# A change to a kernel

A Trainium2 kernel in raw Bass. Each change is traced through the code before it is run; then its result is given, and at the end why.

## The inputs

From the reference program:

~~~python
kernel_name = 'mk_flamingo_gated_d2_seqx_r8_715ac1'
~~~

The reference program's inputs, by name, type and shape:

~~~text
x: float32 [8, 128, 256]
ctx_2048: float32 [8, 128, 256]
g_xattn: float32 [2]
g_ffn: float32 [2]
L0_xattn_Wq: float32 [256, 256]
L0_xattn_bq: float32 [256]
L0_xattn_Wk: float32 [256, 256]
L0_xattn_bk: float32 [256]
L0_xattn_Wv: float32 [256, 256]
L0_xattn_bv: float32 [256]
L0_xattn_Wo: float32 [256, 256]
L0_xattn_bo: float32 [256]
L0_ffn_router_w: float32 [256, 8]
L0_ffn_gate_w: float32 [8, 256, 512]
L0_ffn_up_w: float32 [8, 256, 512]
L0_ffn_down_w: float32 [8, 512, 256]
L1_xattn_q_w: float32 [256, 256]
L1_xattn_q_b: float32 [256]
L1_xattn_k_w: float32 [256, 256]
L1_xattn_k_b: float32 [256]
L1_xattn_v_w: float32 [256, 256]
L1_xattn_v_b: float32 [256]
L1_xattn_k_img_w: float32 [256, 256]
L1_xattn_k_img_b: float32 [256]
L1_xattn_v_img_w: float32 [256, 256]
L1_xattn_v_img_b: float32 [256]
L1_xattn_o_w: float32 [256, 256]
L1_xattn_o_b: float32 [256]
L1_xattn_norm_q_w: float32 [256]
L1_xattn_norm_k_w: float32 [256]
L1_xattn_norm_k_img_w: float32 [256]
L1_ffn_ln1_w: float32 [256]
L1_ffn_ln2_w: float32 [256]
L1_ffn_wq: float32 [256, 2048]
L1_ffn_wk: float32 [256, 2048]
L1_ffn_wv: float32 [256, 2048]
L1_ffn_wo: float32 [2048, 256]
L1_ffn_gate_w: float32 [16, 256]
L1_ffn_eg_w: float32 [16, 176, 256]
L1_ffn_eu_w: float32 [16, 176, 256]
L1_ffn_ed_w: float32 [16, 256, 176]
L1_ffn_sg_w: float32 [352, 256]
L1_ffn_su_w: float32 [352, 256]
L1_ffn_sd_w: float32 [256, 352]
~~~

## The kernel

This version passes the check below. Parts that the changes do not touch are left out, as marked.

~~~python
from contextlib import ExitStack
import concourse.bass as bass
from concourse import mybir
F32 = mybir.dt.float32
F32R = mybir.dt.float32r
BF16 = mybir.dt.bfloat16
ALU = mybir.AluOpType
ACT = mybir.ActivationFunctionType
AX = mybir.AxisListType
B, S, D = 8, 128, 256
P = 128
T = B * S
C = D // P
XH, XD = 16, 16
AH, AD = 16, 128
# ... lines 16 to 22 left out
CTX = 4
# ... lines 24 to 40 left out
def after(eng, sem, n):
    if isinstance(n, int) and n <= 0:
        return
    eng.wait_ge(sem, n)
def build(nc, ctx_d, x_d, wx_d, vec_d, col_d, gate_d, rw0_d, rw1_d, moe0_d, moe1_d, attn_d, attnv_d, out_d):
    stack = ExitStack()
    with stack:
# ... lines 48 to 52 left out
        X = sb("X", [P, B, D])
# ... lines 54 to 89 left out
        class Xb:
            def __init__(m, n, where):
                def buf(name, *shape):
                    return sb(f"x{n}_{name}", [P, *shape], where=where)
# ... lines 94 to 100 left out
                m.mx, m.rden, m.cx = buf("mx", XH), buf("rden", XH), buf("cx", XH, XD)
# ... lines 102 to 149 left out
        araw = [sb(f"araw{i}", [P, 3 * D], where=l1) for i in range(2)]
        ah = [sb(f"ah{i}", [P, 3 * D], F32R, l1) for i in range(2)]
        al = [sb(f"al{i}", [P, 3 * D], F32R, l1) for i in range(2)]
        avraw = sb("avraw", [P, C, 2 * AD], where=l1)
        avh = sb("avh", [P, C, 2 * AD], F32R, l1)
        avl = sb("avl", [P, C, 2 * AD], F32R, l1)
# ... lines 156 to 176 left out
        qT_ = [sb(f"aqT{i}", [P, T], where=g) for i in range(2)]
        kT_ = [sb(f"akT{i}", [P, T], where=g) for i in range(2)]
# ... lines 179 to 202 left out
        dve_chain, pool_chain = sem("dve_chain"), sem("pool_chain")
        phase_end = sem("phase_end")
        class Xs:
            def __init__(s, n):
# ... lines 207 to 214 left out
                s.sub_done = sem(f"x{n}_sub_done")
# ... lines 216 to 269 left out
        aw_in = [sem("aw_in0"), sem("aw_in1")]
        av_in, av_split = sem("av_in"), sem("av_split")
        aw_split, ring_done, ring_act, ring_dve, ahi_done = (
            sem(k) for k in ("aw_split", "ring_done", "ring_act", "ring_dve", "ahi_done"))
        masked, aexp_done, norm_done, wo_done = (sem(k) for k in ("masked", "aexp_done", "norm_done", "wo_done"))
        block = stack.enter_context(nc.Block())
        def pool_wait(pool, sm_, n):
            after(pool, sm_, n)
            if not isinstance(n, int):
                pool.sem_inc(pool_turns, 1)
# ... lines 280 to 282 left out
        def fill(n, bank):
            for _ in range(n):
# ... lines 285 to 288 left out
            return nc.tensor.matmul(out, wl_, xh_, start=False, stop=last, **kw)
        def steps():
            return range(-3, B + 1)
        def has(b):
            return 0 <= b < B
        def first_turns(n):
            first = [("V", 0, "D")] if n == -1 else []
            early = [(name, 2, reader) for name, reader in (("K", "A"), ("V", "D")) if n == -1]
            late = [] if n == 0 else [("K", n + 2, "A")], [] if n in (-2, 0) else [("V", n + 2, "D")]
            def routed(*bs):
                return [("F", b, "A") for b in bs]
            last, end = n == B - 1, n == B
            return [*first, *(routed(0, 1) if last else []), ("cxT", n - 1, "A"), *((f"P{i}", n, "A") for i in range(4)),
                    *(routed(4) if end else []), ("O", n - 1, "D"), *late[0], ("oT", n, "A"), ("Q", n + 2, "A"), *late[1],
                    *(routed(2, 3) if last else []), ("cx", n, "D"), ("xT", n + 3, "A"), *early, *(routed(5, 6, 7) if end else [])]
        def second_turns(n):
            ins = {B - 4: [0], B - 3: [1], B - 2: [2], B - 1: [3]}.get(n, [])
            return [*([("Q2", 0, "D")] if n == -1 else []), ("Q", n + 2, "A"), ("cxT", n - 1, "A"), *((f"P{i}", n, "A") for i in range(4)),
                    ("xT", n + 3, "A"), *(("F", b, "D") for b in ins), ("O", n - 1, "D"), ("oT", n, "A"),
                    *([("Q2", n + 2, "D")] if n > -2 else []), ("cx", n, "D"),
                    *(("F", b, "D") for b in {B - 1: [4], B: [5, 6, 7]}.get(n, []))]
        def turns_of(L):
            return [turn for n in steps() for turn in (first_turns, second_turns)[L](n) if has(turn[1])]
        turns = [turns_of(L) for L in range(2)]
        turn_no = [{(name, b): k for k, (name, b, _) in enumerate(order)} for order in turns]
        reads_no = [{(name, b): sum(r == reader for _, _, r in order[:k + 1]) for k, (name, b, reader) in enumerate(order)} for order in turns]
        def turn_bank(L, name, b):
            return PS[:, 4 + turn_no[L][name, b] % 4, :]
        def head_product(pe, h, par, which, half, si, cs=range(C)):
            w, out = which * D, PS[:, si % 4, :]
            for c in cs:
                m = three(pe, out, ah[par][:, w + c * P:w + (c + 1) * P], al[par][:, w + c * P:w + (c + 1) * P],
                          tTh[:, c, half * HALF:(half + 1) * HALF], tTl[:, c, half * HALF:(half + 1) * HALF], c == 0, c == C - 1)
            if c == C - 1:
                m.then_inc(ring_done, 1)
        def value_product(pe, k, si, ts=range(2)):
            for t in ts:
                t0 = (2 * k + t) * S
                for c in range(C):
                    m = three(pe, PS[:, si % 4, t * 2 * AD:(t + 1) * 2 * AD], tTh[:, c, t0:t0 + S], tTl[:, c, t0:t0 + S],
                              avh[:, c, :], avl[:, c, :], c == 0, c == C - 1)
            if t == 1:
                m.then_inc(ring_done, 1)
        def router_product(b):
            for c in range(C):
                m = nc.tensor.matmul(PS[:, 2, b * E0:(b + 1) * E0], rT[:, c, b * S:(b + 1) * S], rw[:, c, 0:E0], start=(c == 0), stop=(c == C - 1))
            return m
        def xattn_pe(pe, L):
            s, m_ = xs[L], xbs[L]
            half_of = {"K": (0, 0), "VQ"[1 - L]: (0, D), "VQ"[L]: (1, 0), "O": (1, D)}
# ... lines 339 to 341 left out
            def read(name, b):
                reader = turns[L][turn_no[L][name, b]][2]
                pe.wait_ge(s.act_free if reader == "A" else s.dve_free, reads_no[L][name, b])
            def bank(name, b):
                k = turn_no[L][name, b]
                if k >= 4:
                    read(*turns[L][k - 4][:2])
                return turn_bank(L, name, b)
            def rows_to_columns(name, b, src):
                out = bank(name, b)
                for c in range(C):
                    m = nc.tensor.transpose(out[:, c * P:(c + 1) * P], src[:, c * P:(c + 1) * P], ident[:, :])
# ... lines 354 to 357 left out
            def columns(name, b, src):
                out = bank(name, b)
                for o in range(C):
                    for c in range(C):
                        m = nc.tensor.matmul(out[:, o * P:(o + 1) * P], weights(name, c, o * P, (o + 1) * P), src[:, c, :], start=(c == 0), stop=(c == C - 1))
                m.then_inc(s.turn_done, 1)
            def rows(name, b, src):
                out = bank(name, b)
                for c in range(C):
                    m = nc.tensor.matmul(out[:, 0:D], src[:, c, :], weights(name, c, 0, D), start=(c == 0), stop=(c == C - 1))
                m.then_inc(s.turn_done, 1)
            def keys(b):
                pe.wait_ge(s.ctx_in[b % CTX], 16 * (b // CTX + 1))
                if b == 0:
                    pe.wait_ge(wx_in[0][0], 16)
                columns("K", b, m_.cT[b % CTX])
# ... lines 374 to 382 left out
            def scores(b):
# ... lines 384 to 386 left out
                after(pe, s.sub_done, 2 * b)
# ... lines 388 to 400 left out
            def values(b):
                read("P3", b)
                if L == 0:
                    read("V", b)
                out = bank("oT", b)
                for h in range(XH):
                    r0, k = 32 * (h % 4), h // 4
                    v = m_.v17[:, b % 3, h, :] if L == 0 else V1[:, b, h, :]
                    place = 4 * (h % HT // 2) + 2 * (h // HT) + h % 2
                    m = nc.tensor.matmul(out[r0:r0 + XD + 1, k * S:(k + 1) * S], v, m_.probT[:, place, :], start=True, stop=True)
                m.then_inc(s.turn_done, 1)
            def values_back(b):
                read("oT", b)
                out = bank("cx", b)
# ... lines 415 to 417 left out
            def values_columns(b):
                read("cx", b)
                rows_to_columns("cxT", b, m_.cx[:, :, :].rearrange("p h d -> p (h d)"))
            def output(b):
                read("cxT", b)
                rows("O", b, m_.cxT)
# ... lines 424 to 438 left out
            if L == 0:
# ... lines 440 to 442 left out
                for n in steps():
# ... lines 444 to 462 left out
                    if has(n + 2) and n != 0:
                        keys(n + 2)
                    if has(n):
                        values(n)
# ... lines 467 to 475 left out
                    if last:
                        pe.wait_ge(late_in, 48)
                        pe.wait_ge(s.sub_done, 2 * B)
# ... lines 479 to 482 left out
                        router(3)
                        routed_turn(6)
                        for b in range(4, 7):
                            router(b)
                        routed_turn(7)
                    if has(n + 3):
                        normed(n + 3)
                    if n == -1:
                        keys(2)
                        rows("V", 2, m_.cT[2])
                return
            pe.wait_ge(Es.kv_free, 2 * B)
            pe.wait_ge(Es.kt_free, B)
            fill(4, 7)
            for n in steps():
                if has(n + 1):
                    scores(n + 1)
                if n == -1:
                    query_squares(0)
                if has(n + 2):
                    queries(n + 2)
# ... lines 504 to 511 stand in the diff
                if has(n + 3):
                    normed(n + 3)
                if B - 4 <= n < B:
                    input_turn(n - B + 4)
                if has(n - 1):
                    output(n - 1)
                if has(n):
                    values(n)
# ... lines 520 to 540 stand in the diff
            s, m_ = xs[L], xbs[L]
            def turn(name, b):
                act.wait_ge(s.turn_done, turn_no[L][name, b] + 1)
                return turn_bank(L, name, b)
            def copy(name, b, dst, n):
                nc.scalar.activation(dst, turn(name, b)[:, 0:n], ACT.Copy).then_inc(s.act_free, 1)
            def columns(name, b, dst):
                copy(name, b, dst[:, :, :].rearrange("p c s -> p (c s)"), D)
            def keys(b):
                k = turn("K", b)
                for c in range(C):
                    for odd in range(2):
                        m = nc.scalar.activation(m_.k2T[b % 2][:, c, odd, :], k[:, c * P:(c + 1) * P], ACT.Identity,
                                                 bias=masked_bk[:, c, odd:odd + 1], scale=pair_rows[:, odd:odd + 1])
                m.then_inc(s.act_free, 1)
            def queries(b):
                q = turn("Q", b)
                for c in range(C):
                    part = q[:, c * P:(c + 1) * P]
                    if L:
                        nc.scalar.activation(m_.sq[:, c, :], part, ACT.Square, bias=col("bq1", c))
                        m = nc.scalar.activation(m_.qT[b % 2][:, c, :], part, ACT.Identity, bias=scaled_bq[:, c:c + 1], scale=col("nq1", c))
# ... lines 563 to 565 left out
            def exps(b, g):
                act.wait_ge(s.sub_done, 2 * b + g + 1)
# ... lines 568 to 571 left out
            def pt(b, i):
                copy(f"P{i}", b, m_.probT[:, 4 * i:4 * i + 4, :].rearrange("p t s -> p (t s)"), 4 * S)
# ... lines 574 to 582 left out
            def value_rows_back(n):
                copy("oT", n, m_.oT[:, :, :].rearrange("p k s -> p (k s)"), 4 * S)
            def routed(b):
                nc.scalar.activation(rT[:, :, b * S:(b + 1) * S], turn("F", b)[:, 0:D].rearrange("p (c s) -> p c s", c=C), ACT.Copy).then_inc(s.act_free, 1)
            if L == 0:
                for n in steps():
# ... lines 589 to 600 left out
                    if n == -1:
                        keys(1)
# ... lines 603 to 605 left out
                    if has(n + 2) and n not in (-1, 0):
                        keys(n + 2)
# ... lines 608 to 614 left out
                    if n == -1:
                        columns("xT", 2, m_.xT)
                        keys(2)
# ... lines 618 to 644 left out
        def mean_square(src, tmp, dst):
            return nc.vector.tensor_tensor_reduce(out=tmp, in0=src, in1=src, scale=1.0 / D, scalar=RMS_EPS, op0=ALU.mult, op1=ALU.add, accum_out=dst)
# ... lines 647 to 653 left out
        def power(pool, norm, b0=0):
            use = [(n, a) for n, a, _ in POWERS].index((norm, b0))
# ... lines 656 to 658 left out
        def powered(dve, norm, b0=0):
            dve.wait_ge(rstd_done, 1 + [(n, a) for n, a, _ in POWERS].index((norm, b0)))
# ... lines 661 to 670 left out
        def input_rows(eng, b):
            eng.wait_ge(in_power_done, 1 + [b0 <= b < b1 for b0, b1 in INPUTS].index(True))
            eng_ = nc.gpsimd if b < MOST else nc.vector
            eng_.tensor_scalar(FX[:, b, :], X[:, b, :], mv[:, b, 0:1], in_rstd[:, b:b + 1], ALU.subtract, ALU.mult).then_inc(n_done if b < MOST else n_last, 1)
        def input_high(act, b):
            act.wait_ge(xs[1].turn_done, turn_no[1]["F", b] + 1)
# ... lines 677 to 679 left out
        def input_low(dve, b):
            dve.wait_ge(thi_done, b + 1)
            for c in range(C):
                m = nc.vector.scalar_tensor_tensor(out=tTl[:, c, b * S:(b + 1) * S], in0=turn_bank(1, "F", b)[:, c * P:(c + 1) * P], scalar=col("ln1", c),
                                                   in1=tTh[:, c, b * S:(b + 1) * S].bitcast(F32), op0=ALU.mult, op1=ALU.subtract)
# ... lines 685 to 690 left out
        def ln_scale(out, src, b, eng=None):
            return (eng or nc.vector).tensor_scalar(out, src, mv[:, b, 0:1], rstd[:, b:b + 1], ALU.subtract, ALU.mult)
        def xattn_dve(dve, L, ch, rest_of_rows=None):
            s, m_ = xs[L], xbs[L]
            def turn(name, b):
                dve.wait_ge(s.turn_done, turn_no[L][name, b] + 1)
                return turn_bank(L, name, b)
            def values(b):
                nc.vector.tensor_tensor(m_.v17[:, b % 3, :, 0:XD], turn("V", b)[:, 0:D].rearrange("p (h d) -> p h d", d=XD),
                                        vec("bv0").rearrange("p (h d) -> p h d", d=XD), ALU.add).then_inc(s.dve_free, 1)
            def softmax(b, g):
# ... lines 702 to 705 left out
                nc.vector.tensor_tensor(m_.prob[b % 2][:, 8 * g:8 * g + 8, :], sc, m8.unsqueeze(2).broadcast_to([P, 8, S]), ALU.subtract).then_inc(s.sub_done, 1)
            def normalise(b):
                o = turn("cx", b).rearrange("p (h d) -> p h d", d=32)
                ch.link(nc.vector.reciprocal(m_.rden[:, :].unsqueeze(2), o[:, :, XD:XD + 1]))
                nc.vector.tensor_tensor(m_.cx[:, :, :], o[:, :, 0:XD], m_.rden[:, :].unsqueeze(2).broadcast_to([P, XH, XD]), ALU.mult).then_inc(s.dve_free, 1)
            def query_mean(b):
                nc.vector.tensor_scalar(q_mean[:, b:b + 1], turn("Q2", b)[:, 0:1], XD / D, XD * RMS_EPS, ALU.mult, ALU.add).then_inc(s.dve_free, 1)
            def output(b):
                o = turn("O", b)
                dve.wait_ge(s.res_done, b + 1)
                nc.vector.scalar_tensor_tensor(out=X[:, b, :], in0=o[:, 0:D], scalar=tg[:, L:L + 1], in1=X[:, b, :], op0=ALU.mult, op1=ALU.add).then_inc(s.dve_free, 1)
                dve.wait_ge(s.dve_free, reads_no[L]["O", b])
                stats = nc.vector.bn_stats(st[:, b, :], X[:, b, :])
                if L and b + 1 in [b1 for _, b1 in INPUTS]:
                    ch.link(stats)
                    input_moments(ch, [b1 for _, b1 in INPUTS].index(b + 1))
                elif L == 0 and b in (EARLY - 1, MOST - 1, MOST, B - 1):
# ... lines 723 to 726 left out
            if L == 0:
                for n in steps():
                    if has(n + 1):
                        softmax(n + 1, 0)
                    if n == -1:
                        values(0)
# ... lines 733 to 736 left out
                    if has(n + 2) and n not in (-2, 0):
                        values(n + 2)
                    if n == -1:
                        values(2)
                    if n == B - 2:
                        output(n - 1)
                    if n == B - 1:
                        moments(ch, MOST, MOST + 1)
                    if has(n):
                        normalise(n)
                    if n + EARLY in range(EARLY, B):
                        rest_of_rows(n + EARLY)
                    if n == MOST - 1:
                        moments(ch, 0, EARLY)
                    if n == MOST:
                        moments(ch, EARLY, MOST)
                    if n == B - 1:
                        routed_row(MOST)
                moments(ch, MOST + 1, B)
                routed_row(B - 1)
                return
            for n in steps():
                if has(n + 1):
                    softmax(n + 1, 0)
                if n == -1:
                    query_mean(0)
                if has(n + 1):
# ... lines 764 to 774 stand in the diff
                    input_low(dve, 5)
                    input_rows(dve, B - 1)
                    input_low(dve, 6)
# ... lines 778 to 784 stand in the diff
        def routing_constants():
            for e in range(E0):
                nc.gpsimd.memset(tile_starts[:, e:e + 1], float(e * P))
                if e:
                    nc.gpsimd.memset(upto[:, e, 0:e], float(P))
                nc.gpsimd.memset(upto[:, e, e:], 0.0)
            for j in range(SLOTS):
                nc.gpsimd.memset(tile_ids[:, j:j + 1], float(j))
            for e in range(E0):
                nc.gpsimd.memset(rank8[:, e:e + 1], float(E0 - e))
        def xattn_pool(pool, L):
            s, m_ = xs[L], xbs[L]
            def normed(b):
                if b >= 2:
                    pool.wait_ge(s.turn_done, turn_no[L]["xT", b - 2] + 1)
                powered(pool, *group(("ln1", "ln3")[L], b))
                ln_scale(m_.xn[b % 2][:, :], X[:, b, :], b, nc.gpsimd).then_inc(s.ln_done, 1)
            def residual(b):
                pool.wait_ge(s.bo_scaled, 1)
                pool.wait_ge(s.ln_done, b + 1)
                nc.gpsimd.tensor_tensor(X[:, b, :], X[:, b, :], vec(f"bo{L}"), ALU.add).then_inc(s.res_done, 1)
# ... lines 806 to 813 left out
            def queries(b):
                pool.wait_ge(s.dve_free, reads_no[L]["Q2", b])
# ... lines 816 to 823 left out
            if L:
                queries(0)
                queries(1)
            residual(0)
            for n in range(B):
                if not L and n + 3 in range(EARLY, B):
                    power(pool, "ln1", n + 3)
                if not L and n == 2:
                    routing_constants()
                if L and n == 1:
                    power(pool, "ln3", EARLY)
                if n + 3 < B:
                    normed(n + 3)
                if L and n + 2 < B:
                    masked_keys(n + 2)
                    queries(n + 2)
                if n + 1 < B:
                    residual(n + 1)
                if not L and n in (EARLY, MOST):
                    b0 = n // MOST * EARLY
                    power(pool, "ln2", b0)
# ... lines 845 to 850 stand in the diff
                    input_rows(pool, n - 3)
                if L and n == 5:
                    input_rows(pool, 2)
                    input_rows(pool, 3)
        def xattn_sp(sp):
            s = xs[0]
            def load(b):
                if b >= CTX:
                    sp.wait_ge(s.turn_done, turn_no[0]["V", b - CTX] + 1)
                sp.dma_start(xb0.cT[b % CTX][:, :, :], ctx_d[b]).then_inc(s.ctx_in[b % CTX], 16)
            def expert_weights(e):
                sp.dma_start(WE[:, e, :], moe0_d[e]).then_inc(Es.w_in, 16)
            def weights(i, half):
                sp.dma_start(WX[i][:, half, :, :], wx_d[i, half]).then_inc(wx_in[i][half], 16)
            def rows(part):
                b0, b1 = X_PARTS[part]
                sp.dma_start(X[:, b0:b1, :], x_d[b0:b1].rearrange("b s d -> s b d")).then_inc(x_in[part], 16)
            rows(0)
            sp.dma_start(cols[:, :, :].rearrange("p a c -> p (a c)"), col_d).then_inc(col_in, 16)
            load(0)
            weights(0, 0)
# ... lines 872 to 902 left out
        def is_shared(j):
            return isinstance(j, int) and j < SJ
        def acc(half, c):
            return PS[:, 4 + 2 * half + c, :]
        def is_last_tile(j):
            return isinstance(j, int) and j == J1 - 1
# ... lines 909 to 913 left out
        def moe_pe(pe):
# ... lines 915 to 960 left out
            def down(u, half, par, split):
                pe.wait_ge(s.w_split, split)
# ... lines 963 to 972 left out
            def down_in_rows(u, half, par, split):
                pe.wait_ge(s.w_split, split)
# ... lines 975 to 980 left out
            def tile(j, par, cnt):
                pe.wait_ge(s.w_split, 4 * j + 2)
                for half in range(2):
# ... lines 984 to 992 left out
                    elif half:
                        down(u - 1, 0, par, 4 * j + 4)
                    elif not is_first(j):
                        down(u - 1, 1, 1 - par, 4 * j)
                if isinstance(j, int) and j == SJ - 2:
# ... lines 998 to 1004 left out
        def moe_act(act):
# ... lines 1006 to 1016 left out
            def tile(j, par, cnt):
# ... lines 1018 to 1035 left out
                if isinstance(j, int) and j == SJ - 2:
# ... lines 1037 to 1040 left out
        def moe_dve(dve, ch):
# ... lines 1042 to 1059 left out
            def logits():
# ... lines 1061 to 1064 left out
                v.tensor_tensor(lg[:, :, :].rearrange("p (g k) e -> p g k e", k=2), scores, most.unsqueeze(3).broadcast_to([P, 4, 2, E1]), ALU.subtract).then_inc(s.lg_out, 1)
# ... lines 1066 to 1085 left out
            for half in range(2):
                dve.wait_ge(wo_done, AH + half)
                for k, c in enumerate((1, 0)):
# ... lines 1089 to 1102 left out
            for u, steps_ in enumerate(((logits,), (probabilities, largest), (chosen, weights), (), (), ())):
# ... lines 1104 to 1109 left out
        def moe_pool(pool):
            s = f1
            def split(j, par, a0, a1, k):
                nc.gpsimd.tensor_copy(wh[par][:, a0:a1], wraw[par][:, a0:a1]).then_inc(s.w_split, 1)
                pool_wait(pool, s.w_split, 4 * j + k + 1)
                nc.gpsimd.tensor_tensor(wl[par][:, a0:a1], wraw[par][:, a0:a1], wh[par][:, a0:a1].bitcast(F32), ALU.subtract).then_inc(s.w_split, 1)
            def tile(j, par, cnt):
                pool_wait(pool, s.w_in[par], 16 * cnt + 16)
                early = isinstance(j, int) and j < 2
                if not early:
                    pool_wait(pool, s.u_done, 2 * j - 2)
                split(j, par, 0, 2 * D, 0)
                if not early:
                    pool_wait(pool, s.d_done, 2 * j - 2)
                split(j, par, 2 * D, 3 * D, 2)
# ... lines 1125 to 1162 left out
        def is_last(j):
            return isinstance(j, int) and j == SLOTS - 1
        def is_first(j):
            return isinstance(j, int) and j == 0
        def is_second(j):
            return isinstance(j, int) and j == 1
        def tile_rows(d, j):
            return d.rearrange("(j p) n -> j p n", p=P)[bass.ds(j, 1), :, :].rearrange("a p n -> (a p) n")
        def ffn_pe(pe):
            s = Es
            pe.wait_ge(xs[0].act_free, reads_no[0]["F", B - 1])
            router_product(B - 1).then_inc(s.lg_done, 1)
            def keys_values(i):
                b = KEYS[i]
                after(pe, s.kv_free, 2 * i - 4 if i < MOST else 0)
                for c in range(C):
                    src = xb0.cT[b % CTX][:, c, :] if i < CTX else rT[:, c, b * S:(b + 1) * S]
                    m = nc.tensor.matmul(kv_bank(i), src, WX[1][:, 0, c, :], start=(c == 0), stop=(c == C - 1))
# ... lines 1181 to 1268 left out
        def low_weights(eng, e, mat, c, done):
            eng.tensor_tensor(wgl[mat][:, c, :], expert_columns(e, mat, c), wgh[mat][:, c, :].bitcast(F32), ALU.subtract).then_inc(done, 1)
# ... lines 1271 to 1436 left out
        def ffn_pool(pool):
# ... lines 1438 to 1444 left out
            def low_parts(j):
                e = pool.value_load(ex[0:1, bass.ds(j, 1)], min_val=0, max_val=E0 - 1)
                pool_wait(pool, s.w_high, 4 * j + 2)
                low_weights(nc.gpsimd, e, 0, 1, s.w_low[1])
                pool_wait(pool, s.w_high, 4 * j + 3)
# ... lines 1450 to 1471 left out
        def ffn_sp(sp):
# ... lines 1473 to 1478 left out
            def tile(j, par, i):
                if not is_first(j) and not (isinstance(j, int) and j + 2 >= SLOTS):
# ... lines 1481 to 1494 left out
        PRE_RING, PER_RING, PRE_RA, PRE_RD, PER_R = 8, 12, 6, 2, 6
        LOOPS = (AH - 4) // 4
        def attn_pe(pe):
            def proj(h, par, which, half, si):
                head_product(pe, h, par, which, half, si)
            def values(k, si):
                value_product(pe, k, si)
            def pairs(lhs, rhs, half, si):
# ... lines 1503 to 1505 left out
                m.then_inc(ring_done, 1)
            def turn(h, half, si):
# ... lines 1508 to 1510 left out
                m.then_inc(ring_done, 1)
            def wo(h, par, last=False):
                pe.wait_ge(aw_split, 4 * h + 4)
                for half in range(2):
                    for c in range(C):
                        w0 = 2 * D + c * P
                        m = three(pe, acc(half, c), ah[par][:, w0:w0 + P], al[par][:, w0:w0 + P],
# ... lines 1518 to 1520 left out
            def head(h, place, pair, first=False):
                si, par, n = PRE_RING, place % 2, 1 - place % 2
                a, d = PRE_RA + PER_R * h, PRE_RD + PER_R * h
                pe.wait_ge(ring_act, a)
                pe.wait_ge(ring_dve, d if first else d - 2)
                pairs(qT_[par], kT_[par], 0, si)
                pe.wait_ge(aw_split, 4 * h + 6)
                proj(h + 1, n, 0, 0, si + 1)
                pe.wait_ge(ring_dve, d if first else d - 1)
                pairs(qT_[par], kT_[par], 1, si + 2)
                pe.wait_ge(ring_dve, d)
                proj(h + 1, n, 0, 1, si + 3)
                if not first:
                    wo(h - 1, n)
                pe.wait_ge(ring_dve, d + 1)
                proj(h + 1, n, 1, 0, si + 4)
                pe.wait_ge(ring_act, a + 1)
                proj(h + 1, n, 1, 1, si + 5)
                pe.wait_ge(ring_dve, d + 2)
                turn(h, 0, si + 6)
                pe.wait_ge(ring_act, a + 2)
                turn(h, 1, si + 7)
                if pair is not None:
                    pe.wait_ge(av_split, 2 * pair + 2)
                    for u in range(2):
                        pe.wait_ge(ring_dve, d + 3 + u)
                        values(2 * par + u, si + 8 + u)
                for half in range(2):
                    pe.wait_ge(ring_act, a + 3 + half)
                    if pair is None:
                        pe.wait_ge(ring_dve, d + 3 + half)
                    pairs(v4[:, place, :], pT, half, si + (8 if pair is None else 10) + half)
# ... lines 1553 to 1556 left out
                        nc.tensor.matmul(acc(b // 4, c)[:, b % 4 * S:(b % 4 + 1) * S], Z[:, b, c * P:(c + 1) * P], ident[:, :], start=False, stop=True, skip_group_check=True)
            def last_head(h, par):
                si, a, d = PRE_RING - 2, PRE_RA + PER_R * h - 2, PRE_RD + PER_R * h
                pe.wait_ge(ring_act, a)
                pe.wait_ge(ring_dve, d - 2)
                pairs(qT_[par], kT_[par], 0, si)
                pairs(qT_[par], kT_[par], 1, si + 1)
                pe.wait_ge(ring_dve, d)
                wo(h - 1, 1 - par)
                residual(0, 2)
                turn(h, 0, si + 2)
                residual(2, 4)
                turn(h, 1, si + 3)
                for half in range(2):
                    pe.wait_ge(ring_dve, d + 1 + half)
                    pe.wait_ge(ring_act, a + 1 + half)
                    pairs(v4[:, h % 4, :], pT, half, si + 4 + half)
                residual(4, B)
                pe.wait_ge(ring_dve, d + 4)
                wo(h, par, True)
            pe.wait_ge(ring_act, 1)
            pe.wait_ge(xs[1].dve_free, reads_no[1]["F", B - 1])
# ... lines 1579 to 1586 stand in the diff
            pe.wait_ge(xs[1].act_free, sum(r == "A" for _, _, r in turns[1]))
            open_acc()
            head(0, 0, 1, True)
            with pe.Fori(0, LOOPS) as i:
                for k in range(1, 5):
                    head(4 * i + k, k % 4, 2 * i + k // 2 + 1)
            head(AH - 3, 1, AH // 2 - 1)
            head(AH - 2, 2, None)
            last_head(AH - 1, 1)
        def attn_act(act):
            def copy(dst, half, r, si, done):
                act.wait_ge(ring_done, r + 1)
                nc.scalar.activation(dst[:, half * HALF:(half + 1) * HALF], PS[:, si % 4, :], ACT.Copy).then_inc(done, 1)
            def exps(h, half):
                act.wait_ge(masked, 2 * h + half + 1)
                for t in range(4):
                    b = 4 * half + t
                    nc.scalar.activation(sm[:, b, :], sm[:, b, :], ACT.Exp, bias=nmx[:, b:b + 1], scale=AD ** -0.5,
                                         accum_out=sums[:, b:b + 1]).then_inc(aexp_done, 1)
            def values(k, place, r, si):
                act.wait_ge(ring_done, r + 1)
                nc.scalar.activation(v4[:, place:place + 2, 2 * k * S:(2 * k + 2) * S].rearrange("p s (t d) -> p s t d", d=AD),
                                     PS[:, si % 4, :].rearrange("p (t s d) -> p s t d", s=2, d=AD), ACT.Copy).then_inc(ring_act, 1)
            def head(h, place, last=False, makes_values=True):
                par, n, late = place % 2, 1 - place % 2, 2 if last else 0
                r, si = PRE_RING + h * PER_RING - late, PRE_RING - late
                at, vt = (2, 4) if last else (6, 10 if makes_values else 8)
                for half in range(2):
                    exps(h, half)
                    if not last:
                        copy(qT_[n], half, r + 1 + 2 * half, si + 1 + 2 * half, ring_act)
                for half in range(2):
                    copy(pT, half, r + at + half, si + at + half, ring_act)
                if makes_values:
                    for u in range(2):
                        values(2 * par + u, (place // 2 * 2 + 2) % 4, r + 8 + u, si + 8 + u)
# ... lines 1623 to 1636 stand in the diff
                    head(4 * i + k, k % 4)
            head(AH - 3, 1)
            head(AH - 2, 2, makes_values=False)
            head(AH - 1, 3, True, False)
        def attn_dve(dve, ch):
            v = nc.vector
            def keys(dst, half, r, si):
                dve.wait_ge(ring_done, r + 1)
                v.tensor_copy(dst[:, half * HALF:(half + 1) * HALF], PS[:, si % 4, :]).then_inc(ring_dve, 1)
            def low_part(h, half, si):
                dve.wait_ge(ahi_done, 2 * h + half + 1)
                cols = slice(half * HALF, (half + 1) * HALF)
                split_lo(oTl[:, cols], PS[:, si % 4, :], oTh[:, cols]).then_inc(ring_dve, 1)
            def mask(h, half, r, si, d):
                dve.wait_ge(ring_done, r + 1)
                part = sm[:, 4 * half:4 * half + 4, :]
                v.tensor_tensor(part, PS[:, si % 4, :].rearrange("p (t s) -> p t s", s=S),
                                causal[:, :].unsqueeze(1).broadcast_to([P, 4, S]), ALU.add).then_inc(ring_dve, 1)
                dve.wait_ge(ring_dve, d + 1)
                m4 = nmx[:, 4 * half:4 * half + 4]
                ch.link(v.tensor_reduce(m4, part, AX.X, ALU.max))
                v.tensor_scalar(m4, m4, -(AD ** -0.5), None, ALU.mult).then_inc(masked, 1)
            def norm(h, half):
                dve.wait_ge(aexp_done, 8 * h + 4 * half + 4)
                part = sm[:, 4 * half:4 * half + 4, :]
                r4 = rsum[:, 4 * half:4 * half + 4]
                ch.link(v.reciprocal(r4, sums[:, 4 * half:4 * half + 4]))
                v.tensor_tensor(part, part, r4.unsqueeze(2).broadcast_to([P, 4, S]), ALU.mult).then_inc(norm_done, 1)
            def head(h, par, last=False, with_values=True):
                n, late = 1 - par, 2 if last else 0
                r, si, d = PRE_RING + h * PER_RING - late, PRE_RING - late, PRE_RD + PER_R * h
                step, vt = (1, 4) if last else (2, 10 if with_values else 8)
                for half in range(2):
                    mask(h, half, r + step * half, si + step * half, d + half)
                for half in range(2):
                    norm(h, half)
                if not last:
                    for half in range(2):
                        keys(kT_[n], half, r + 4 + half, si + 4 + half)
# ... lines 1676 to 1682 stand in the diff
            with dve.Fori(0, LOOPS) as i:
                ch.base, ch.n = start + i * steps, 0
                for k in range(1, 5):
                    head(4 * i + k, k % 2)
            ch.leave(start, steps, LOOPS)
# ... lines 1688 to 1718 stand in the diff
            input_power(pool, 3)
            input_power(pool, 4)
            power(pool, "ln4")
            pool.wait_ge(xs[1].dve_free, reads_no[1]["O", B - 1])
            nc.gpsimd.memset(causal[:, :], 0.0).then_inc(const_done, 1)
            pool.wait_ge(const_done, 4)
            nc.gpsimd.affine_select(out=causal[:, :], in_=causal[:, :], compare_op=ALU.is_ge, fill=NEG, base=0,
                                    pattern=[[-1, S]], channel_multiplier=1).then_inc(const_done, 1)
            head(1, 1, 0, True, 1)
            powered(pool, "ln4")
            for b in range(B):
                ln_scale(Z[:, b, :], X[:, b, :], b, nc.gpsimd).then_inc(z_done, 1)
            with pool.Fori(1, AH // 2 - 1) as i:
                head(2 * i, 0, i)
                head(2 * i + 1, 1, i, pair=i + 1)
            head(AH - 2, 0, AH // 2 - 1)
            head(AH - 1, 1, AH // 2 - 1)
        def attn_sp(sp):
            def load(par, src):
                sp.dma_start(araw[par][:, :], src).then_inc(aw_in[par], 16)
            def load_values(m):
                after(sp, av_split, 2 * m)
                sp.dma_start(avraw[:, :, :].rearrange("p c n -> p (c n)"), attnv_d[bass.ds(m, 1), :, :].rearrange("a p n -> (a p) n")).then_inc(av_in, 16)
            def load_heads(i):
                for par in range(2):
                    sp.wait_ge(aw_split, 4 * (2 * i + par) - 4)
# ... lines 1745 to 1755 left out
        def _(sp):
# ... lines 1757 to 1766 left out
        def _(pool):
# ... lines 1768 to 1790 left out
        def _(act):
# ... lines 1792 to 1801 left out
        def _(pe):
# ... lines 1803 to 1810 left out
        def _(dve):
# ... lines 1812 to 1908 left out
~~~

## The check

Each version is built for the chip and then run in the instruction-level simulator with its race detector on. The run must end, and the outputs must be finite and agree with the reference within bounds. A version can fail by a data race, a semaphore race, a deadlock, NaN or inf, wrong values, a read of memory that it has not written, or a refusal by the build. The simulator fills memory that was never written with NaN and refuses most reads of bytes that still belong to an earlier tile. The race detector takes semaphore waits and drains, with what follows from them, as order. Queue order serves between TensorE's matmuls and transposes, except in the row-tile case below; on another engine it does not order a compute instruction's write after an earlier compute instruction's read, whatever the distance. It also counts as data races, when nothing orders them, two engines on one PSUM bank and 32-partition quadrant, reads included; two matmuls from different row tiles of one tiling mode into one bank and quadrant; and two Pool instructions in which different Q7 cores both read or both write the same 16 partitions, the cores being counted from each operand's start partition. A wait on an engine's compute instruction covers its earlier compute instructions. Most reads of SBUF or PSUM bytes last written under another tensor's name are refused, padding included.

## Change 1, to the kernel above

~~~diff
--- before.py
+++ after.py
@@ -504,8 +504,7 @@
                 if has(n - 1):
                     values_columns(n - 1)
                 if n == B:
-                    pe.wait_ge(av_split, 2)
-                    value_product(pe, 0, 2, (0,))
+                    head_product(pe, 0, 0, 1, 0, 1, (0,))
                 if has(n):
                     for i in range(4):
                         pt(n, i)
@@ -520,21 +519,25 @@
                 if has(n + 2) and n > -2:
                     query_squares(n + 2)
                 if n == B - 1:
-                    pe.wait_ge(s.sub_done, 2 * B)
                     pe.wait_ge(aw_split, 2)
                     read("F", 3)
                     head_product(pe, 0, 0, 0, 0, 0, (0,))
                 if has(n):
                     values_back(n)
+                if n == B - 2:
+                    pe.wait_ge(s.sub_done, 2 * B)
+                    pe.wait_ge(av_split, 2)
+                    value_product(pe, 0, 2)
                 if n == B - 1:
                     head_product(pe, 0, 0, 0, 0, 0, (1,))
                     input_turn(4)
-            value_product(pe, 0, 2, (1,))
             input_turn(5)
-            head_product(pe, 0, 0, 1, 0, 1)
+            head_product(pe, 0, 0, 1, 0, 1, (1,))
             input_turn(6)
             value_product(pe, 1, 3)
             input_turn(7)
+            pe.wait_ge(ring_act, 2)
+            value_product(pe, 2, 2)
         def split_lo(lo, src, hi):
             return nc.vector.tensor_tensor(lo, src, hi.bitcast(F32), ALU.subtract)
         def xattn_act(act, L):
@@ -764,11 +767,14 @@
                     softmax(n + 1, 1)
                 if n == -1:
                     rest_of_rows()
+                if n == B - 2:
+                    normalise(n)
                 if B - 4 <= n < B:
                     input_low(dve, n - B + 4)
                 if has(n - 1):
                     output(n - 1)
                 if n == B - 1:
+                    normalise(n)
                     input_rows(dve, MOST)
                 if n == B:
                     nc.vector.tensor_scalar(ms[:, :].unsqueeze(2), mv[:, :, 1:2], LN_EPS, None, ALU.add).then_inc(stats_done, 1)
@@ -778,7 +784,7 @@
                     input_low(dve, 7)
                 if has(n + 2) and n > -2:
                     query_mean(n + 2)
-                if has(n):
+                if has(n) and n < B - 2:
                     normalise(n)
                 if n == B - 1:
                     input_low(dve, 4)
@@ -845,6 +851,13 @@
                     for b in range(b0, n):
                         powered(pool, "ln2", b0)
                         ln_scale(FX[:, b, :], X[:, b, :], b, nc.gpsimd).then_inc(Es.n_done, 1)
+                if L and n == 1:
+                    value_weights(pool, 0)
+                if L and n == 2:
+                    pool.wait_ge(aw_in[0], 16)
+                    head_split(pool, 0, 0, 0, 0, 2 * D, 0)
+                if L and n == 4:
+                    head_split(pool, 0, 0, 2 * D, 2 * D, D, 2)
                 if L and n in (3, 5):
                     input_power(pool, n // 2 - 1)
                 if L and n in (3, 4):
@@ -1579,8 +1592,6 @@
             proj(0, 0, 0, 1, 4)
             pe.wait_ge(ring_dve, 1)
             proj(0, 0, 1, 1, 5)
-            pe.wait_ge(ring_act, 2)
-            values(2, 6)
             pe.wait_ge(ring_act, 3)
             values(3, 7)
             pe.wait_ge(xs[1].dve_free, sum(r == "D" for _, _, r in turns[1]))
@@ -1623,14 +1634,14 @@
                 for half in range(2):
                     copy(oTh, half, r + vt + half, si + vt + half, ahi_done)
             act.wait_ge(xs[1].dve_free, reads_no[1]["O", B - 1])
-            copy(qT_[0], 0, 0, 0, ring_act)
+            copy(qT_[0], 0, 1, 0, ring_act)
+            values(0, 0, 0, 2)
             input_high(act, MOST)
             input_high(act, B - 1)
-            for k in range(2):
-                values(k, 0, (1, 3)[k], 2 + k)
-            copy(qT_[0], 1, 4, 4, ring_act)
-            for k in range(2, 4):
-                values(k, 0, 4 + k, 4 + k)
+            values(1, 0, 3, 3)
+            values(2, 0, 4, 6)
+            copy(qT_[0], 1, 5, 4, ring_act)
+            values(3, 0, 7, 7)
             head(0, 0)
             with act.Fori(0, LOOPS) as i:
                 for k in range(1, 5):
@@ -1676,7 +1687,7 @@
                 for half in range(2):
                     low_part(h, half, si + vt + half)
             keys(kT_[0], 0, 2, 1)
-            keys(kT_[0], 1, 5, 5)
+            keys(kT_[0], 1, 6, 5)
             dve.wait_ge(const_done, 5)
             head(0, 0)
             start, steps = ch.base + ch.n, 16
@@ -1688,31 +1699,30 @@
             head(AH - 3, 1)
             head(AH - 2, 0, with_values=False)
             head(AH - 1, 1, True)
+        def head_split(pool, h, par, dst, src, n, k):
+            nc.gpsimd.tensor_copy(ah[par][:, dst:dst + n], araw[par][:, src:src + n]).then_inc(aw_split, 1)
+            pool_wait(pool, aw_split, 4 * h + k + 1)
+            nc.gpsimd.tensor_tensor(al[par][:, dst:dst + n], araw[par][:, src:src + n], ah[par][:, dst:dst + n].bitcast(F32), ALU.subtract).then_inc(aw_split, 1)
+        def value_weights(pool, m):
+            pool_wait(pool, av_in, 16 * m + 16)
+            if isinstance(m, int) and m == 1:
+                pool_wait(pool, ring_done, PRE_RING)
+            elif not (isinstance(m, int) and m == 0):
+                pool_wait(pool, ring_done, PRE_RING + (2 * m - 3) * PER_RING + 10)
+            nc.gpsimd.tensor_copy(avh[:, :, :], avraw[:, :, :]).then_inc(av_split, 1)
+            pool_wait(pool, av_split, 2 * m + 1)
+            nc.gpsimd.tensor_tensor(avl[:, :, :], avraw[:, :, :], avh[:, :, :].bitcast(F32), ALU.subtract).then_inc(av_split, 1)
         def attn_pool(pool):
-            def split(h, par, dst, src, n, k):
-                nc.gpsimd.tensor_copy(ah[par][:, dst:dst + n], araw[par][:, src:src + n]).then_inc(aw_split, 1)
-                pool_wait(pool, aw_split, 4 * h + k + 1)
-                nc.gpsimd.tensor_tensor(al[par][:, dst:dst + n], araw[par][:, src:src + n], ah[par][:, dst:dst + n].bitcast(F32), ALU.subtract).then_inc(aw_split, 1)
-            def value_weights(m):
-                pool_wait(pool, av_in, 16 * m + 16)
-                if isinstance(m, int) and m == 1:
-                    pool_wait(pool, ring_done, PRE_RING)
-                elif not (isinstance(m, int) and m == 0):
-                    pool_wait(pool, ring_done, PRE_RING + (2 * m - 3) * PER_RING + 10)
-                nc.gpsimd.tensor_copy(avh[:, :, :], avraw[:, :, :]).then_inc(av_split, 1)
-                pool_wait(pool, av_split, 2 * m + 1)
-                nc.gpsimd.tensor_tensor(avl[:, :, :], avraw[:, :, :], avh[:, :, :].bitcast(F32), ALU.subtract).then_inc(av_split, 1)
             def head(h, par, cnt, first=False, pair=None):
                 pool_wait(pool, aw_in[par], 16 * cnt + 16)
                 if not first:
                     pool_wait(pool, ring_done, PRE_RING + (h - 2) * PER_RING - 4)
-                split(h, par, 0, 0, 2 * D, 0)
+                head_split(pool, h, par, 0, 0, 2 * D, 0)
                 if pair is not None:
-                    value_weights(pair)
+                    value_weights(pool, pair)
                 if not first:
                     pool_wait(pool, wo_done, h - 1)
-                split(h, par, 2 * D, 2 * D, D, 2)
-            head(0, 0, 0, True, 0)
+                head_split(pool, h, par, 2 * D, 2 * D, D, 2)
             input_power(pool, 2)
             input_rows(pool, 4)
             input_rows(pool, 5)
~~~

### Trace

1. Hunks in order.
- PE, second cross-attention: at n == B, `value_product(...,(0,))` becomes `head_product(pe,0,0,1,0,1,(0,))` in bank 1.
- PE tail: `value_product(pe,0,2)` moves whole to n == B-2 with the `sub_done` and `av_split` waits. Later come K's c=1 part in bank 1 and `value_product(pe,2,2)` in bank 2 after `ring_act` 2.
- DVE: `normalise(B-2)` moves before `input_low` and `output`. `normalise(B-1)` moves before `input_rows(dve, MOST)`.
- Pool: `value_weights(pool,0)` and two `head_split` calls move into `xattn_pool` at n = 1, 2, 4.
- attn_pe: `values(2,6)` and its wait go.
- ACT and DVE attention preludes: new ring numbers.
- Pool: the helpers are hoisted and `head(0, 0, 0, True, 0)` goes.

2. Ring numbering. New PE completions on `ring_done`: V0 bank 2 gives 1, Q half 0 bank 0 gives 2, K half 0 bank 1 gives 3, V1 bank 3 gives 4, V2 bank 2 gives 5, Q half 1 bank 0 gives 6, K half 1 bank 1 gives 7, V3 bank 3 gives 8. Consumers wait r+1 with r = 1 (Q0), 0 (V0), 3, 4, 5 (Q1), 7 and on DVE 2, 6. Each matches its product, and `si % 4` gives 0, 2, 3, 2, 0, 3, 1, 1. The total is 8 = PRE_RING.

3. Bank reuse. `ring_act`: Q0 1, V0 2, V1 3, V2 4, Q1 5, V3 6 = PRE_RA. V2 overwrites bank 2 after `ring_act` 2, which is V0's copy. Q1 overwrites bank 0 after `ring_act` 1, K1 bank 1 after `ring_dve` 1, V3 bank 3 after `ring_act` 3. These close.

4. Can PE hang at `pe.wait_ge(ring_act, 2)`? ACT first waits for `dve_free` at O of b=7. DVE reaches that output from PE turns issued before the wait. ACT then needs `ring_done` 2 and 1, both issued. `input_high` for the last rows stands behind these and holds nothing PE waits for there. No cycle.

5. Operands of the earlier V0: `tTh`, `tTl` blocks 0 and 1. `input_low(1)` runs on DVE at n = 5. PE waits `sub_done` 16, given by `softmax(7,1)` at n = 6, later on DVE, and that wait covers the earlier instructions. The bank 2 score readers are covered too. V2 reads blocks 4 and 5: `input_low(dve,5)` precedes `input_rows(dve,B-1)`. The PE input turn's own wait lines are left out, so its cover for the block 7 row is not shown; nothing is rested on it.

6. Pool hoists. `value_weights(pool,0)` waits `av_in` 16 and raises `av_split` to 2; `head_split` raises `aw_split` to 2 then 4, with its `aw_in[0]` wait placed before the first one. The second split reads the same landed `araw[0]`. The loads on SP and the layout of these buffers are left out, so reuse of their bytes cannot be decided.

7. DVE order against the turn table. `second_turns` is not altered. For B = 8, n = 6, `ins` gives F2 and the list is cxT5, P0..P3 of 6, F2, O5, oT6, cx6. The D readers in order are F2, O5, cx6. Let M be the D count before them: `reads_no` is M+1 for F2, M+2 for O5, M+3 for cx6. The moved code runs `normalise(6)`, `input_low(2)`, `output(5)`. The increments are now cx6 at M+1, F2 at M+2, O5 at M+3. (`input_low`'s increment is in a left-out line, but the passing table counts F2 as a D read.)

8. Does DVE hang on cx6 early? cx6 sits four turns after P3 of 6, read by ACT. O5's bank was P1's and oT6's was P2's, all ACT reads. PE reaches cx6 without F2 or O5 being consumed, so no deadlock.

9. Do PE's waits mistake one read for another? At n = 7, `values_columns(6)` first does `read("cx",6)`, M+3, meaning all three are done. The following bank waits for F2 (M+1) and O5 (M+2) come after that. PE is closed.

10. DVE's own wait in `output(5)`: `scalar_tensor_tensor(out=X[:, b, :], ...).then_inc(s.dve_free, 1)`, then `dve.wait_ge(s.dve_free, reads_no[L]["O", b])`, then `bn_stats(st[:, b, :], X[:, b, :])`. The threshold is M+2. Before the change, F2 gave M+1 and the output itself M+2, so the wait meant the write of X[:,5,:] was complete. Now cx6 and F2 already give M+2, and the output's own increment is M+3. The wait passes with the output still in flight. Does queue order close it? The Trainium skill's VectorE page says the DRAIN does not make a same-engine read-after-write safe without a semaphore. Nothing stands between the write and `bn_stats` apart from that short wait.

11. Middle and last trips. n = 5 keeps F1, O4, Q2, cx5 order, so `output(4)` waits right. At n = 7 the code does F3, O6, cx7, then F4: the table's order again, so `output(6)` and later are right. Only n = 6 is permuted. `m_.cx` overwrite by `normalise(6)` still follows turn cx6, which lies after cxT5, so that hazard closes.

12. Ranking. The ring renumbering, bank reuse and progress hold. The write of X[:,5,:] and its `bn_stats` read on VectorE are unordered on every schedule, since the wait's count is supplied by earlier instructions. The forecast is a data race in `output(5)` of the second cross-attention.

Verdict before the run: it fails with a data race (chance of passing: 5 in 100).

### Result

The version failed with a data race.

~~~text
RaceCondition: Single-core race (core 0)
READ(X) without proper synchronization with prior op WRITE(X) which is DVE instruction #374, but this READ is only synchronized with DVE instructions through #373.
Prior Instruction I-6693 : DVE TensorScalarPtr wait:S[x1_res_done]>=6 out=[dt.float32@X_set+1280:[[2048, 128], [1, 256]]] in=[dt.float32@PS_set+3072:[[4096, 128], [1, 256]], dt.float32@tg_set+1:[[4, 128], [1, 1]], dt.float32@X_set+1280:[[2048, 128], [1, 256]]] op0=AluOpType.mult reverse0=False op1=AluOpType.add reverse1=False apply_transpose=False is_tensor_scalar_addr=False is_scalar_tensor_tensor=True is_tensor_tensor_scan=False negate_second_output=False  update:S[x1_dve_free]++1
Current Instruction I-6695 : DVE BNStats wait:S[x1_dve_free]>=23 out=[dt.float32@st_set+30:[[48, 128], [1, 6]]] in=[dt.float32@X_set+1280:[[2048, 128], [1, 256]]]  update:S[dve_chain]++1
~~~

## Trying a fix

Step 10 found this: I-6693 writes X[:,5,:], and I-6695's wait `x1_dve_free` >= 23 is step 10's M+2, already supplied through #373. `reads_no` must follow DVE's new order; correcting it keeps the early `normalise(B - 2)` and mends PE's thresholds for F2 and O5.

~~~diff
--- before.py
+++ after.py
@@ -312,5 +312,9 @@
         turns = [turns_of(L) for L in range(2)]
         turn_no = [{(name, b): k for k, (name, b, _) in enumerate(order)} for order in turns]
-        reads_no = [{(name, b): sum(r == reader for _, _, r in order[:k + 1]) for k, (name, b, reader) in enumerate(order)} for order in turns]
+        def early_cx(order):
+            moved, at = ("cx", B - 2, "D"), order.index(("F", 2, "D"))
+            return [*order[:at], moved, *(turn for turn in order[at:] if turn != moved)]
+        reads_no = [{(name, b): sum(r == reader for _, _, r in order[:k + 1]) for k, (name, b, reader) in enumerate(order)}
+                    for order in (turns[0], early_cx(turns[1]))]
         def turn_bank(L, name, b):
             return PS[:, 4 + turn_no[L][name, b] % 4, :]
~~~

The counts become cx6 M+1, F2 M+2, O5 M+3, so `output(5)` waits for its own increment, 24. Turn numbers, banks and ACT counts stay. PE's `read("cx", 6)` now asks only for cx6, while the banks of F2 and O5 are guarded by their own new thresholds. What remains is a fault hidden behind this one, likely in the hoisted Pool splits, whose buffer layout and loads are left out, or in the early V2 product. Chance of passing: 82 in 100.

The patched version passed the check.

The run confirms that `output(5)` now waits for its own increment and that PE still progresses; the patched version was not run on a chip. The patch cures the fault and keeps the early `normalise(B - 2)`, giving up no part of the change. PE's old thresholds for F2 and O5 were one low, but step 9's wait for cx6 at M+3 already covered them. The feared hidden fault did not show.

## Why change 1 failed

The rule comes from the message: a read must be synchronised with the earlier write, and queue order on VectorE does not do this. Before the change, the turn table and the DVE's program of the second cross-attention listed their D reads in the same order, so each threshold of `reads_no` reached the instruction it was named for.

A chip may be exposed too. The Trainium skill's VectorE page measures stale reads between consecutive DVE instructions without an effective semaphore, in the tail of a tile just written. This `bn_stats` reads the whole row from its first column and is not run on a chip, so a stale read by this pair is not shown.

The trace in hindsight. The forecast was right, by the right cause. Steps 7 and 10 decided it, and both hold. Step 7 took the increment of `input_low` from the table because its line is left out; the message's threshold, already met by earlier instructions, agrees with that. Step 6 left the bytes of the hoisted splits undecided and step 5 left the input turn's wait open. The patched version leaves those hoists and the ring renumbering untouched, so its pass settles them for the simulator only. The trace named no second fault, and the runs showed none.

To carry over. When an instruction that increments a counting semaphore is moved past another increment of that semaphore on its engine, recount every threshold taken from a separate order table, including the engine's waits on its own increments. A wait that earlier increments can already fill does not by itself cover the write just before it.
